# A change to a kernel

A Trainium2 kernel in Tile for eight cores. Each change is traced through the code before it is run; then its result is given, and at the end why.

## The inputs

From the reference program:

~~~python
kernel_name = 'mk_adaln_d1_jaxref_r4_345ef3'
~~~

The reference program's inputs, by name, type and shape, before any split over the cores:

~~~text
L0_attn_x: bfloat16 [16, 512, 256]
L0_attn_w_qkv: bfloat16 [256, 768]
L0_attn_w_proj: bfloat16 [256, 256]
L0_attn_b_proj: bfloat16 [256]
L0_ffn_router_weight: bfloat16 [16, 256]
L0_ffn_router_bias: bfloat16 [16]
L0_ffn_w_gate: bfloat16 [16, 128, 256]
L0_ffn_w_up: bfloat16 [16, 128, 256]
L0_ffn_w_down: bfloat16 [16, 256, 128]
L0_c: bfloat16 [16, 256]
L0_wmod: bfloat16 [256, 1536]
~~~

## The kernel

This version passes the check below. Parts that the changes do not touch are left out, as marked.

~~~python
from contextlib import ExitStack
import numpy as np
import concourse.tile as tile
from concourse import mybir
F32 = mybir.dt.float32
BF = mybir.dt.bfloat16
ALU = mybir.AluOpType
AF = mybir.ActivationFunctionType
SHARD = ("core_a", "core_b", "hbm")
GROUPS = [list(range(8))]
NB, S, D, H, E = 2, 512, 256, 16, 16
def input_shard_spec():
    return {
        "L0_attn_x": (SHARD, None, None),
        "L0_c": (SHARD, None),
        "L0_ffn_w_gate": (SHARD, None, None),
        "L0_ffn_w_up": (SHARD, None, None),
        "L0_ffn_w_down": (SHARD, None, None),
    }
def _trig():
    inv = (1.0 / np.float32(10000.0) ** (np.arange(0, 16, 2, dtype=np.float32) / np.float32(16))).astype(np.float32)
    ang = (np.arange(S, dtype=np.float32)[None, :] * inv[:, None]).astype(np.float32)
    c, s = np.cos(ang), np.sin(ang)
    full = np.tile(np.concatenate([c, c, s, s], 0), (4, 1)).astype(np.float32)
    odd = (np.arange(128) // 32 % 2)[:, None]
    return np.concatenate([full, full * (1 - odd), full * odd], 1).astype(np.float32)
def _fold():
    r = np.arange(128)
    return ((r[:, None] // 32 == r[None, :] // 32) & (r[:, None] % 16 == r[None, :] % 16)).astype(np.float32)
CHUNKS = [(0, 0), (0, 1), (1, 0), (1, 1)]
def kernel(tc, ins, outs):
    nc = tc.nc
    V, G, A, T = nc.vector, nc.gpsimd, nc.scalar, nc.tensor
    x_in, c_in = ins["L0_attn_x"], ins["L0_c"]
    out = outs[0]
    out_v = out[:, :, :].rearrange("(r b) (c t p) f -> b c t p r f", b=2, c=2, t=2, p=128)
    npbf = mybir.dt.np(BF)
    trig_d = nc.inline_tensor(_trig(), name="trig_tab")
    fold_d = nc.inline_tensor(_fold().astype(npbf), name="fold_tab")
    id_d = nc.inline_tensor(np.eye(128, dtype=np.float32), name="ident_tab")
    idb_d = nc.inline_tensor(np.eye(128).astype(npbf), name="identb_tab")
    with ExitStack() as ctx:
        cst = ctx.enter_context(tc.tile_pool(name="cst", bufs=1))
        wrk = ctx.enter_context(tc.tile_pool(name="wrk", bufs=2))
        ppool = ctx.enter_context(tc.tile_pool(name="ppool", bufs=1))
        early = ExitStack()
        erl = early.enter_context(tc.tile_pool(name="erl", bufs=1))
        dram = ctx.enter_context(tc.tile_pool(name="dram", bufs=1, space=tile.bass.MemoryType.DRAM))
        ps = ctx.enter_context(tc.psum_pool(name="ps", bufs=1))
        xt = [cst.tile([128, 4, D], BF, name=f"xt{b}") for b in range(NB)]
        ct = cst.tile([128, 2, 2], BF, name="ct")
        idf = cst.tile([128, 128], F32, name="idf")
        wmod = erl.tile([128, 2, 1536], BF, name="wmod")
        wqkv = erl.tile([128, 2, 768], BF, name="wqkv")
        trig = erl.tile([128, 3, S], F32, name="trig")
        fold = cst.tile([128, 128], BF, name="fold")
        wmod_v = ins["L0_wmod"][:, :].rearrange("(k p) n -> p k n", p=128)
        wqkv_v = ins["L0_attn_w_qkv"][:, :].rearrange("(k p) n -> p k n", p=128)
# ... lines 59 to 63 left out
        A.dma_start(out=wmod[:, :, 0:512], in_=wmod_v[:, :, 0:512])
        nc.sync.dma_start(out=wqkv[:, :, 0:512], in_=wqkv_v[:, :, 0:512])
        idb = cst.tile([128, 128], BF, name="idb")
        nc.sync.dma_start(out=idb[:], in_=idb_d[:, :])
        A.dma_start(out=trig[:].rearrange("p a s -> p (a s)"), in_=trig_d[:, :])
        nc.sync.dma_start(out=fold[:], in_=fold_d[:, :])
        nc.sync.dma_start(out=idf[:], in_=id_d[:, :])
        nc.sync.dma_start(out=xt[1][:], in_=x_in[1].rearrange("(t p) f -> p t f", p=128))
        nc.sync.dma_start(out=wmod[:, :, 512:1536], in_=wmod_v[:, :, 512:1536])
        nc.sync.dma_start(out=wqkv[:, :, 512:768], in_=wqkv_v[:, :, 512:768])
        wg = erl.tile([128, 2, D], BF, name="wg")
        nc.sync.dma_start(out=wg[:], in_=ins["L0_ffn_w_gate"][:, :, :].rearrange("e i h -> i e h"))
        wu = erl.tile([128, 2, D], BF, name="wu")
        nc.sync.dma_start(out=wu[:], in_=ins["L0_ffn_w_up"][:, :, :].rearrange("e i h -> i e h"))
        wd = erl.tile([128, 2, 2, 128], BF, name="wd")
        for j in range(2):
            nc.sync.dma_start(out=wd[:, j], in_=ins["L0_ffn_w_down"][j].rearrange("(k p) i -> p k i", p=128))
        wproj = cst.tile([128, 2, D], BF, name="wproj")
        nc.sync.dma_start(out=wproj[:], in_=ins["L0_attn_w_proj"][:, :].rearrange("(k p) n -> p k n", p=128))
        bproj = cst.tile([128, D], BF, name="bproj")
        nc.sync.dma_start(out=bproj[:], in_=ins["L0_attn_b_proj"][:].partition_broadcast(128))
        rw = cst.tile([16, D], BF, name="rw")
        nc.sync.dma_start(out=rw[:], in_=ins["L0_ffn_router_weight"][:, :])
        rbias = cst.tile([128, E], BF, name="rbias")
        nc.sync.dma_start(out=rbias[:], in_=ins["L0_ffn_router_bias"][:].partition_broadcast(128))
        wmine = cst.tile([128, 2, 6, 128], BF, name="wmine")
        wall = cst.tile([128, 8, 2, 6, 128], BF, name="wall")
        wall_f = wall[:].rearrange("p r j q i -> p r (j q i)")
        ev = {(b, c): [cst.tile([128, 8, D if c else 2 * D], BF, name=f"ev{b}{c}{t}") if (b, c) == (1, 1) else
                       dram.tile([8, 128, 2 * D], BF, name=f"ev{b}{c}{t}") for t in range(1 + (b and c))] for b, c in CHUNKS}
        okall = cst.tile([128, 8, 16], F32, name="okall")
# ... lines 95 to 97 left out
        wz = erl.tile([128, 512], BF, name="wz")
        V.memset(wz[:], 0.0)
        wps = ps.tile([128, 512], F32, tag="b7", name="wps")
        for i in range(20):
            T.matmul(wps[:], lhsT=wz[:, 0:128], rhs=wz[:], start=True, stop=True)
        mhalf = cst.tile([128, 4], F32, name="mhalf")
        G.memset(mhalf[:], -0.5)
        onesf = cst.tile([128, 128], F32, name="onesf")
        G.memset(onesf[:], 1.0)
        s64 = cst.tile([128, 128], BF, name="s64")
        G.memset(s64[:], 1.0 / 64)
        modT = cst.tile([128, 12, 2], F32, name="modT")
        def layernorm_stats(src4, n, nm):
            st = wrk.tile([128, n, 6], F32, tag=f"st{n}", name=f"st_{nm}")
            mv = wrk.tile([128, n, 2], F32, tag=f"mv{n}", name=f"mv_{nm}")
            rs = wrk.tile([128, n], F32, tag=f"rs{n}", name=f"rs_{nm}")
            for t in range(n):
                V.bn_stats(st[:, t], src4[:, t])
                V.bn_aggr(mv[:, t], st[:, t])
            V.tensor_scalar(rs[:], mv[:, :, 1], 1e-5, None, ALU.add)
            G.tensor_tensor(rs[:], rs[:], mhalf[:, :n], ALU.pow)
            return mv, rs
        parts = cst.tile([128, 2, 3, 2], BF, name="parts")
        def silu_parts():
            th = cst.tile([128, 4], F32, name="th")
            sc = cst.tile([128, 2, 2], F32, name="sc")
            r1 = cst.tile([128, 2, 2], F32, name="r1")
# ... lines 125 to 139 left out
        def modulation(kinds):
            k0, n = kinds[0], len(kinds)
            box = []
            def pe():
                mps = etile([128, 2 * n, 3, 2], F32, f"mps{k0}")
                box.append(mps)
                for i in range(2 * n):
                    col = k0 * 256 + i * 128
                    for k in range(2):
                        T.matmul(mps[:, i].rearrange("p a b -> p (a b)"), lhsT=wmod[:, k, col:col + 128],
                                 rhs=parts[:, k].rearrange("p a b -> p (a b)"), start=k == 0, stop=k == 1)
            def ev():
                V.tensor_reduce(modT[:, 2 * k0:2 * k0 + 2 * n], box[0][:].rearrange("p i a b -> p i b a"),
                                mybir.AxisListType.X, ALU.add)
                for i in (1, 4):
                    if i in kinds:
                        V.tensor_scalar(modT[:, 2 * i:2 * i + 2], modT[:, 2 * i:2 * i + 2], 1.0, None, ALU.add)
                for i in (2, 5):
                    if i in kinds:
                        g = modT[:, 2 * i:2 * i + 2]
                        mag, sgn = (wrk.tile([128, 2, 2], F32, tag=f"{n}", name=f"{n}{i}") for n in ("mag", "sgn"))
                        V.tensor_scalar(sgn[:], g, 0.0, 0.5, ALU.is_ge, ALU.subtract)
                        V.scalar_tensor_tensor(mag[:], g, -1.0, g, ALU.mult, ALU.max)
                        V.tensor_scalar(mag[:], mag[:], 0.25, 2.0, ALU.max, ALU.mult)
                        V.tensor_mul(g, mag[:], sgn[:])
            return [(pe, ev)]
        wqk = erl.tile([128, 2, 32, 32], BF, name="wqk")
        wv4 = wqkv[:, :, 0:512].rearrange("p k (h d) -> p k h d", d=16)
        hT, QT, KT, VV = [], [], [], []
        etag, enum = [0], ["b4", "b5", "b6", "b7"]
        def etile(shape, dt, name):
            etag[0] = (etag[0] + 1) % len(enum)
            return ps.tile(shape, dt, tag=enum[etag[0]], name=name)
        def rotated_weights():
            for k in range(2):
                yield V.tensor_copy(wqk[:, k, :, 0:16], wv4[:, k])
                yield V.tensor_scalar(wqk[:, k, :, 16:24], wv4[:, k, :, 8:16], -1.0, None, ALU.mult)
                yield V.tensor_copy(wqk[:, k, :, 24:32], wv4[:, k, :, 0:8])
        def normed(b, mv, rs):
            hn = erl.tile([128, 4, D], BF, tag="hn", name=f"hn{b}")
            for t in range(4):
                V.tensor_scalar(hn[:, t], xt[b][:, t], mv[:, t, 0:1], rs[:, t:t + 1], ALU.subtract, ALU.mult)
            return hn
        def project_h(b, hn):
            ht = erl.tile([128, 2, S], BF, name=f"hT{b}")
            hT.append(ht)
            QT.append(cst.tile([128, 4, S], BF, name=f"QT{b}"))
            KT.append(cst.tile([128, 4, 2, S], BF, name=f"KT{b}"))
            def unit(f):
                box = []
                def pe():
                    pt = etile([128, 4, 128], BF, f"pt{b}{f}")
                    box.append(pt)
                    for t in range(4):
                        T.transpose(pt[:, t], hn[:, t, f * 128:(f + 1) * 128], idb[:])
                def ev():
                    pt = box[0]
                    dst = ht[:, f].rearrange("p (t q) -> p t q", t=4)
                    if f == 0:
                        A.activation(dst, pt[:], AF.Identity, scale=modT[:, 2 + f, b:b + 1], bias=modT[:, f, b:b + 1])
                    else:
                        V.tensor_scalar(dst, pt[:], modT[:, 2 + f, b:b + 1], modT[:, f, b:b + 1], ALU.mult, ALU.add)
                return pe, ev
            return [unit(0), unit(1)]
        def project_qk(b):
            ht = hT[b]
            def proj(g, qk):
                box = []
                def pe():
                    p1 = etile([128, S], F32, f"pq{b}{g}{qk}")
                    box.append(p1)
                    hh = qk * 16 + g * 4
                    for k in range(2):
                        T.matmul(p1[:], lhsT=wqk[:, k, hh:hh + 4, :].rearrange("p h d -> p (h d)"),
                                 rhs=ht[:, k], start=k == 0, stop=k == 1)
                def ev():
                    if qk == 1:
                        V.tensor_mul(KT[b][:, g], box[0][:].unsqueeze(1).to_broadcast([128, 2, S]), trig[:, 1:3])
                    else:
                        aq[g] = erl.tile([128, S], BF, tag="aq", name=f"aq{b}{g}", bufs=2)
                        V.tensor_mul(aq[g][:], box[0][:], trig[:, 0])
                return pe, ev
            def fold_unit(g):
                box = []
                def pe():
                    p2 = etile([128, S], F32, f"pf{b}{g}")
                    box.append(p2)
                    T.matmul(p2[:], lhsT=fold[:], rhs=aq[g][:], start=True, stop=True)
                def ev():
                    (A.copy if b == 0 else V.tensor_copy)(QT[b][:, g], box[0][:])
                return pe, ev
            aq = {}
            u = [proj(0, 0), proj(0, 1)]
            for g in range(4):
                if g < 3:
                    u += [proj(g + 1, 0)]
                u += [fold_unit(g)]
                if g < 3:
                    u += [proj(g + 1, 1)]
            return u
        def project_v(b):
            ht = hT[b]
            vt = cst.tile([128, 4, H, 17], BF, name=f"V{b}")
            G.memset(vt[:, :, :, 16:17], 1.0)
            VV.append(vt)
            def unit(t2):
                box = []
                def pe():
                    p1 = etile([128, 2, D], F32, f"pv{b}{t2}")
                    box.append(p1)
                    for t in range(2):
                        q0 = (t2 * 2 + t) * 128
                        for k in range(2):
                            T.matmul(p1[:, t], lhsT=ht[:, k, q0:q0 + 128], rhs=wqkv[:, k, 512:768],
                                     start=k == 0, stop=k == 1)
                def ev():
                    V.tensor_copy(vt[:, t2 * 2:t2 * 2 + 2, :, 0:16], box[0][:].rearrange("p t (h d) -> p t h d", d=16))
                return pe, ev
            return [unit(0), unit(1)]
        gaw, gbb, bgs = [], [], []
        x1 = [cst.tile([128, 4, D], F32, name=f"x1_{b}") for b in range(NB)]
        def gates(b):
            box, dgs = [], []
            def pre():
                for i, kind in enumerate((2, 5)):
                    for f in range(2):
                        dg = wrk.tile([128, 128], F32, tag="dg", name=f"dg{b}{i}{f}", bufs=4)
                        V.tensor_scalar(dg[:], idf[:], modT[:, 2 * kind + f, b:b + 1], None, ALU.mult)
                        dgs.append(dg)
            def pe():
                gp = etile([128, 2, D], F32, f"gp{b}")
                box.append(gp)
                for i in range(2):
                    for f in range(2):
                        T.matmul(gp[:, i, f * 128:(f + 1) * 128], lhsT=onesf[:], rhs=dgs[2 * i + f][:], start=True, stop=True)
            def ev():
                g2 = cst.tile([128, 2, D], F32, name=f"gate{b}")
                A.copy(g2[:], box[0][:])
                box.append(g2)
                gbb.append(g2)
            def ev2():
                g2 = box[1]
                wp = cst.tile([128, 2, D], BF, name=f"wp{b}")
                for k in range(2):
                    V.tensor_mul(wp[:, k], wproj[:, k], g2[:, 0])
                bg = wrk.tile([128, D], F32, tag="bg", name=f"bg{b}")
                V.tensor_mul(bg[:], bproj[:], g2[:, 0])
                bgc = cst.tile([128, D], BF, name=f"bgc{b}")
                G.tensor_copy(bgc[:], bg[:])
                G.tensor_sub(bg[64:128], bg[64:128], bgc[64:128])
                G.tensor_copy(bgc[64:128], bg[64:128])
                bgs.append(bgc)
                gaw.append(wp)
            return [(None, pre), (pe, ev), (None, ev2)]
        def weights():
            def unit(j, part):
                box = []
                def pe():
                    p1 = etile([128, 3, 128], BF, f"pw{j}{part}")
                    box.append(p1)
                    for n in range(3):
                        q = part * 3 + n
                        src = (wg[:, j, (q % 2) * 128:(q % 2 + 1) * 128] if q < 2 else
                               wu[:, j, (q % 2) * 128:(q % 2 + 1) * 128] if q < 4 else wd[:, j, q % 2])
                        T.transpose(p1[:, n], src, idb[:])
                def ev():
                    V.tensor_copy(wmine[:, j, part * 3:part * 3 + 3], box[0][:])
                return pe, ev
            def send():
                inc = cc.remote_dma_broadcast_einops(wall_f, wmine[:].rearrange("p j q i -> p (j q i)"),
                                                     remote_sem=cc.sems[0], repeat="R p f -> S p R f")
                cc.wait_inc(cc.sems[0], inc, acquire=[wall_f])
            return [unit(j, part) for j in range(2) for part in range(2)] + [(None, send)]
        rwT = cst.tile([128, 2, E], F32, name="rwT")
        rbias_f = cst.tile([128, E], F32, name="rbias_f")
        gs8 = cst.tile([128, 2, 8], F32, name="gs8")
        G.memset(gs8[:], -1e30)
        def router_weights():
            box = []
            def pe():
                p1 = etile([128, 2, E], BF, "prw")
                box.append(p1)
                for f in range(2):
                    T.transpose(p1[:, f], rw[:, f * 128:(f + 1) * 128], idb[0:16, 0:16])
            def ev():
                V.tensor_copy(rwT[:], box[0][:])
                V.tensor_copy(rbias_f[:], rbias[:])
            return [(pe, ev)]
        h2b, cbc, cb_dma, sgs, P, where = {}, {}, {}, {}, {}, {}
        recs = cst.tile([128, 8, H], F32, name="recs")
        flag = cst.tile([1, 1], mybir.dt.int32, name="flag")
        def check():
            rf = recs[:].rearrange("p t h -> p (t h)")
            cl = wrk.tile([128, 128], F32, tag="dg", name="chk_cl", bufs=4)
            okm = cst.tile([128, 1], F32, name="okm")
# ... lines 335 to 338 left out
            cp = ps.tile([128, 1], F32, tag="b4", name="chk_ps")
            T.matmul(cp[:], lhsT=onesf[:], rhs=okm[:], start=True, stop=True)
            yield
            okc = cst.tile([128, 16], F32, name="okc")
# ... lines 343 to 347 left out
        def settle():
            low = cst.tile([1, 1], F32, name="low")
            V.tensor_reduce(low[:], okall[0:1].rearrange("p r f -> p (r f)"), mybir.AxisListType.X, ALU.min)
            V.tensor_scalar(flag[:], low[:], 127.5, None, ALU.is_lt)
        def exact_probabilities(b, c):
            for g in range(4):
                for hp in range(2):
                    for n, bu in enumerate(bursts_of(c)):
                        used = bu[-1][3] + bu[-1][2]
                        P[b, c, 2 * g + hp, n] = ppool.tile([128, 2, used], BF, tag=f"P{c}", bufs=8 if c == 0 else 16,
                                                            name=f"Px{b}{c}{g}{hp}{n}")
                    for i in range(2):
                        r = 64 * hp + 32 * i
                        for tt in range(2):
                            qt = 2 * c + tt
                            w = (qt + 1) * 128
                            s = gu_tile("w0", [128, 512], F32)
                            T.matmul(s[:, :w], lhsT=QT[b][r:r + 32, g, qt * 128:w], rhs=KT[b][r:r + 32, g, i, :w],
                                     start=True, stop=True)
                            sf = mw.tile([128, 512], F32, tag="tn", name=f"sx{nc.get_next_instruction_name()}")
                            V.tensor_copy(sf[:, :w], s[:, :w])
                            G.affine_select(sf[:, w - 128:w], sf[:, w - 128:w], [[-1, 128]], ALU.is_ge, -1e30,
                                            base=0, channel_multiplier=1)
                            mxr = wrk.tile([128, 1], F32, tag="mxr", name=f"mx{nc.get_next_instruction_name()}")
                            V.tensor_reduce(mxr[:], sf[:, :w], mybir.AxisListType.X, ALU.max)
                            V.tensor_scalar(mxr[:], mxr[:], -0.25, None, ALU.mult)
                            pe = mw.tile([128, 512], BF, tag="a2", name=f"pe{nc.get_next_instruction_name()}", bufs=3)
                            A.activation(pe[:, :w], sf[:, :w], AF.Exp, scale=0.25, bias=mxr[:])
                            tp = gu_tile("w1", [128, 4, 128], BF)
                            for kt in range(qt + 1):
                                T.transpose(tp[:, kt], pe[:, kt * 128:(kt + 1) * 128], idb[:])
                                n, q0, off = where[c, kt]
                                d = off + qt * 128 - q0
                                V.tensor_copy(P[b, c, 2 * g + hp, n][:, i, d:d + 128], tp[:, kt])
        def gu_tile(tag, shape, dt):
            return pW.tile(shape, dt, tag=tag, name=f"x{nc.get_next_instruction_name()}")
        def bursts_of(c):
            if c == 0:
                return [[(0, 0, 256, 0), (1, 128, 128, 256)]]
            return [[(0, 256, 256, 0), (1, 256, 256, 256)], [(2, 256, 256, 0), (3, 384, 128, 256)]]
        for c in range(2):
            for n, bu in enumerate(bursts_of(c)):
                for kt, q0, nq, off in bu:
                    where[c, kt] = (n, q0, off)
        sturn = [0]
        def burst(b, c, g, hp, n, tag=None):
# ... lines 394 to 396 left out
            s = pS.tile([128, 2, 512], F32, tag=tag or f"s{sturn[0]}", name=f"s{b}{c}{g}{hp}{n}")
            for kt, q0, nq, off in bu:
                for i in range(2):
                    r = 64 * hp
                    T.matmul(s[:, i, off:off + nq], lhsT=KT[b][r:r + 64, g, i, kt * 128:(kt + 1) * 128],
                             rhs=QT[b][r:r + 64, g, q0:q0 + nq], start=True, stop=True)
            def rest():
                p = ppool.tile([128, 2, used], BF, tag=f"P{c}", name=f"P{b}{c}{g}{hp}{n}", bufs=8 if c == 0 else 16)
                A.activation(p[:], s[:, :, :used], AF.Exp, scale=0.25)
                for kt, q0, nq, off in bu:
                    if kt >= 2 * c:
                        d = off + kt * 128 - q0
                        G.affine_select(p[:, :, d:d + 128], p[:, :, d:d + 128], [[0, 2], [1, 128]],
                                        ALU.is_ge, 0.0, base=0, channel_multiplier=-1)
                P[b, c, 2 * g + hp, n] = p
            return rest
        def bursts(b, c, tags):
            todo = [(g, hp, n) for g in range(4) for hp in range(2) for n in range(c + 1)]
            if len(tags) == 1:
                for k, t in enumerate(todo):
                    rest = burst(b, c, *t, tags[0])
                    yield
                    rest()
                    yield
                return
            rest = burst(b, c, *todo[0], tags[0])
            for k in range(len(todo)):
                after = burst(b, c, *todo[k + 1], tags[(k + 1) % 2]) if k + 1 < len(todo) else None
                yield
                rest()
                rest = after
                yield
        shared = {}
        def chain(b, c, tt, mt=None):
            if (b, c) not in shared:
                shared[b, c] = (wrk.tile([128, 2, 256], F32, tag="h2f", name=f"h2f{b}{c}"),
                                wrk.tile([128, 2, 256], BF, tag="h2b", name=f"h2b{b}{c}", bufs=4),
                                wrk.tile([128, 2, E], F32, tag="r_sg", name=f"r_sg{b}{c}"))
# ... lines 435 to 438 left out
            pv = ps.tile([128, H, 17], F32, tag=mt, name=f"pv{b}{qt}")
# ... lines 440 to 454 left out
            o = wrk.tile([128, H, 16], BF, tag="o", name=f"o{b}{qt}")
            V.tensor_mul(o[:], pv[:, :, 0:16], rec.unsqueeze(2).to_broadcast([128, H, 16]))
            yield
            ot_ps = ps.tile([128, 2, 128], BF, tag=mt, name=f"otp{b}{qt}")
# ... lines 459 to 462 left out
            ot = wrk.tile([128, 2, 128], BF, tag="ot", name=f"ot{b}{qt}")
            V.tensor_copy(ot[:], ot_ps[:])
            yield
            pj = ps.tile([128, 1, D], F32, tag=mt, name=f"pj{b}{qt}")
# ... lines 467 to 472 left out
            st = wrk.tile([128, 1, 6], F32, tag="st1", name=f"st_{nm}")
            mv = wrk.tile([128, 2], F32, tag="mv1", name=f"mv_{nm}")
            rs = wrk.tile([128, 1], F32, tag="rs1", name=f"rs_{nm}")
# ... lines 476 to 479 left out
            G.tensor_tensor(rs[:], rs[:], mhalf[:, :1], ALU.pow)
            V.tensor_copy(x1[b][:, qt], pj[:, 0])
            yield
            h2n = wrk.tile([128, D], F32, tag="h2n", name=f"h2n{b}{qt}")
            V.tensor_scalar(h2n[:], pj[:, 0], mv[:, 0:1], rs[:, 0:1], ALU.subtract, ALU.mult)
            yield
            hp = ps.tile([128, 2, 128], F32, tag=mt, name=f"hp{b}{qt}")
            for f in range(2):
                T.transpose(hp[:, f], h2n[:, f * 128:(f + 1) * 128], idf[:])
            yield
            A.activation(hf[:, 0, tt * 128:(tt + 1) * 128], hp[:, 0], AF.Identity,
                         scale=modT[:, 8, b:b + 1], bias=modT[:, 6, b:b + 1])
            V.tensor_scalar(hf[:, 1, tt * 128:(tt + 1) * 128], hp[:, 1], modT[:, 9, b:b + 1], modT[:, 7, b:b + 1],
                            ALU.mult, ALU.add)
            yield
            lp = ps.tile([128, E], F32, tag=mt, name=f"lp{b}{qt}")
            for f in range(2):
                T.matmul(lp[:], lhsT=hf[:, f, tt * 128:(tt + 1) * 128], rhs=rwT[:, f], start=f == 0, stop=f == 1)
            G.tensor_copy(hb[:, :, tt * 128:(tt + 1) * 128], hf[:, :, tt * 128:(tt + 1) * 128])
            yield
            A.activation(sg[:, tt], lp[:], AF.Exp, scale=-1.0)
            yield
        def router(b, c):
            sg = sgs[b, c]
            def small(shape, nm, dt=F32):
                return wrk.tile(shape, dt, tag=f"r_{nm}", name=f"r_{nm}{b}{c}")
            V.tensor_scalar(sg[:], sg[:], 1.0, None, ALU.add)
            V.reciprocal(sg[:], sg[:])
            ss = small([128, 8, 4], "ss")
            V.tensor_add(ss[:].rearrange("p (t g) d -> p t (g d)", t=2), sg[:],
                         rbias_f[:].unsqueeze(1).to_broadcast([128, 2, E]))
            mx, s3 = small([128, 8, 2], "mx"), small([128, 8, 3], "s3")
            V.tensor_tensor(mx[:], ss[:, :, 0:2], ss[:, :, 2:4], ALU.max)
            V.tensor_add(s3[:, :, 0:2], ss[:, :, 0:2], ss[:, :, 2:4])
            V.tensor_add(s3[:, :, 2:3], mx[:, :, 0:1], mx[:, :, 1:2])
            yield
            V.tensor_reduce(gs8[:, :, 0:4], s3[:].rearrange("p (t g) d -> p t g d", t=2), mybir.AxisListType.X, ALU.max)
            g8, t8 = small([128, 2, 8], "g8"), small([128, 2, 8], "t8")
            pen, mk = small([128, 2, 4], "pen"), small([128, 2, E], "mk")
            wr, wsum = small([128, 2, E], "wr"), small([128, 2], "ws")
            for tt in range(2):
                V.max(g8[:, tt], gs8[:, tt])
            for tt in range(2):
                V.tensor_scalar(pen[:, tt], gs8[:, tt, 0:4], g8[:, tt, 1:2], -1e9, ALU.is_lt, ALU.mult)
            yield
            V.tensor_add(mk[:].rearrange("p t (g d) -> p (t g) d", d=4), ss[:],
                         pen[:].rearrange("p t g -> p (t g)").unsqueeze(2).to_broadcast([128, 8, 4]))
            for tt in range(2):
                V.max(t8[:, tt], mk[:, tt])
            for tt in range(2):
                V.scalar_tensor_tensor(wr[:, tt], mk[:, tt], t8[:, tt, 3:4], sg[:, tt], ALU.is_ge, ALU.mult,
                                       accum_out=wsum[:, tt:tt + 1])
            yield
            V.tensor_scalar(wsum[:], wsum[:], 1e-20, None, ALU.add)
            V.reciprocal(wsum[:], wsum[:])
            wb = small([128, 2, E], "wb", BF)
            for tt in range(2):
                V.tensor_scalar(wb[:, tt], wr[:, tt], wsum[:, tt:tt + 1], 1.25, ALU.mult, ALU.mult)
            cd = dram.tile([16, 256], BF, name=f"cd{b}{c}")
            for tt in range(2):
                nc.sync.dma_start(out=cd[:, tt * 128:(tt + 1) * 128].rearrange("e p -> p e"), in_=wb[:, tt])
            cb = mw.tile([128, E, 256], BF, tag="cb", name=f"cb{b}{c}", bufs=4)
            nc.sync.dma_start(out=cb[:].rearrange("p e q -> p (e q)"),
                              in_=cd[:].rearrange("e q -> (e q)").partition_broadcast(128))
            cbc[b, c] = cb
            yield
        cx = [cc]
        class Piece:
            def __init__(self, b, c, tiles, acc_tag):
                self.b, self.c, self.tiles, self.acc_tag = b, c, tiles, acc_tag
                self.q0, self.w = tiles[0] * 128, len(tiles) * 128
                self.nm = f"{b}{c}{tiles[0]}"
        class Group:
            def __init__(self, p, e, n, last=False):
                self.p, self.e, self.n, self.last = p, e, n, last
            def m1(self, gp, up):
                self.half(0, gp)
                self.half(1, up)
            def half(self, q, dst):
                p, e, n, w = self.p, self.e, self.n, self.p.w
                if q:
                    self.up = dst
                else:
                    self.gp = dst
                if True:
                    for j in range(n):
                        for k in range(2):
                            T.matmul(dst[:, j * w:(j + 1) * w], lhsT=wall[:, (e + j) // 2, (e + j) % 2, q * 2 + k],
                                     rhs=h2b[p.b, p.c][:, k, p.q0:p.q0 + w], start=k == 0, stop=k == 1)
            def tanh(self):
                self.m, self.id = self.n * self.p.w, f"{self.p.nm}{self.e}"
                self.tn = mw.tile([128, 512], F32, tag="tn", name=f"tn{self.id}")
                A.activation(self.tn[:, :self.m], self.gp, AF.Tanh, scale=0.5)
            def gate(self):
                self.gate1()
                self.gate2()
            def gate1(self):
                m = self.m
                self.a1 = mw.tile([128, 512], F32, tag="a1", name=f"a1{self.id}")
                V.scalar_tensor_tensor(self.a1[:, :m], self.tn[:, :m], 1.0, self.gp, ALU.add, ALU.mult)
            def gate2(self):
                m = self.m
                self.a2 = mw.tile([128, 512], BF, tag="a2", name=f"a2{self.id}", bufs=3)
                V.tensor_mul(self.a2[:, :m], self.a1[:, :m], self.up)
            def route(self):
                p, m = self.p, self.m
                self.a3 = mw.tile([128, 512], BF, tag="a3", name=f"a3{self.id}", bufs=5)
                (V if self.last else G).tensor_mul(
                    self.a3[:, :m].rearrange("p (e q) -> p e q", q=p.w), self.a2[:, :m].rearrange("p (e q) -> p e q", q=p.w),
                    cbc[p.b, p.c][:, self.e:self.e + self.n, p.q0:p.q0 + p.w])
            def m3(self):
                p, e = self.p, self.e
                if e == 0:
                    p.acc = ps.tile([128, len(p.tiles), D], F32, tag=p.acc_tag, name=f"acc{p.nm}{nc.get_next_instruction_name()}")
                for j in range(self.n):
                    for i in range(len(p.tiles)):
                        T.matmul(p.acc[:, i], lhsT=self.a3[:, j * p.w + i * 128:j * p.w + (i + 1) * 128],
                                 rhs=wall[:, (e + j) // 2, (e + j) % 2, 4:6].rearrange("p a i -> p (a i)"),
                                 start=(e == 0 and j == 0 and i == 0), stop=(e + j == E - 1), skip_group_check=True)
                return e + self.n == E
        def result(p):
            nt, b, c = len(p.tiles), p.b, p.c
            yt = wrk.tile([128, nt, D], F32, tag=f"yt{nt}", name=f"yt{p.nm}", bufs=1)
            V.tensor_mul(yt[:], p.acc[:], gbb[b][:, 1:2].to_broadcast([128, nt, D]))
            p.mo = wrk.tile([128, nt, D], BF, tag=f"mo{nt}", name=f"mo{p.nm}", bufs=3 if nt == 2 else 2)
            t0 = 2 * c + p.tiles[0]
            V.tensor_add(p.mo[:], yt[:], x1[b][:, t0:t0 + nt])
        def send(p):
            nt, b, c = len(p.tiles), p.b, p.c
            piece = p.tiles[0] if nt == 1 else 0
            d, sem = ev[b, c][piece], cx[0].sems[1 + CHUNKS.index((b, c)) + piece]
            inc = cx[0].remote_dma_broadcast_einops(d[:], p.mo[:].rearrange("p t f -> p (t f)"), remote_sem=sem,
                                                    repeat="R p f -> S p R f" if b and c else "R p f -> S R p f")
            cx[0].wait_inc(sem, inc, acquire=[d[:]])
            for i, tt in enumerate(p.tiles):
                src = d[:, :, i * D:(i + 1) * D]
                nc.sync.dma_start(out=out_v[b, c, tt], in_=src if b and c else src.rearrange("r p f -> p r f"))
        def groups_of(p):
            n = 512 // p.w
            return [Group(p, e, n) for e in range(0, E, n)]
        def every(*gens):
            for g in gens:
                yield from g
        def units(todo):
            back = None
            for pe, evac in todo:
                if back:
                    back()
                if pe:
                    pe()
                back = evac
                yield
            back()
            yield
        def hold(gen):
            while mw is None:
                yield
            yield from gen
        active, mw = [], None
        def spawn(gen, delay=0):
            active.append([delay, gen])
        def beats(n=None):
            while active and (n is None or n > 0):
                for it in list(active):
                    if it[0] > 0:
                        it[0] -= 1
                    else:
                        try:
                            next(it[1])
                        except StopIteration:
                            active.remove(it)
                if n is not None:
                    n -= 1
        with tc.manual_schedule(engines={mybir.EngineType.DVE}):
# ... lines 654 to 656 left out
            for pe, evac in modulation([0, 1]) + project_h(0, hn0):
                pe()
                evac()
            st1 = layernorm_stats(xt[1], 4, "a1")
        psS = ExitStack()
        pS = psS.enter_context(tc.psum_pool(name="pS", bufs=1))
        ET = mybir.EngineType
        manual = ExitStack()
        manual.enter_context(tc.manual_schedule(engines={ET.PE, ET.Activation, ET.DVE, ET.Pool}))
        hn1 = []
        def later_h():
            hn1.append(normed(1, *st1))
        first = project_qk(0) + project_v(0) + modulation([2, 3, 4, 5])
        spawn(units(first))
        spawn(bursts(0, 0, ["s0", "s1"]), 5)
        beats(len(first) + 1)
        enum[:] = ["b6", "b7"]
        rest1 = gates(0) + weights() + router_weights() + [(None, later_h)]
        spawn(units(rest1))
        beats(5 + 16 - len(first) - 1)
        def second():
            yield from units(project_h(1, hn1[0]))
            yield from units(project_qk(1) + project_v(1) + gates(1))
        n1 = len(rest1) + 1 - (5 + 16 - len(first) - 1)
        spawn(second(), n1)
        spawn(chain(0, 0, 0), 2)
        spawn(every(chain(0, 0, 1), hold(router(0, 0))), 4)
        spawn(bursts(0, 1, ["s0", "s1"]))
        beats(32)
        early.close()
        mw = ctx.enter_context(tc.tile_pool(name="mw", bufs=2, reuse_waits="tile"))
        spawn(chain(0, 1, 0))
        spawn(every(chain(0, 1, 1), router(0, 1)), 2)
        spawn(bursts(1, 0, ["s0", "s1"]))
        beats(16)
        pieces = [Piece(0, 0, [0, 1], "b7"), Piece(0, 1, [0, 1], "b7"), Piece(1, 0, [0, 1], "b6"),
                  Piece(1, 1, [0], "b7"), Piece(1, 1, [1], "b6")]
        todo = [g for p in pieces for g in groups_of(p)]
        for g in todo[-2:]:
            g.last = True
        inflight, closing, sending, last = [], [], [], []
        def finish_pieces():
            if sending:
                send(sending.pop(0))
            if closing:
                p = closing.pop(0)
                result(p)
                sending.append(p)
        def close(g):
            if g.m3():
                closing.append(g.p)
        def slow_moe(plan):
            k = 0
            for on in plan:
                g = None
                if on:
                    g = todo.pop(0)
                    if k % 2 and k > 2:
                        g.half(0, ps.tile([128, 512], F32, tag="b5", name=f"gs{k}")[:])
                        g.half(1, ps.tile([128, 512], F32, tag="b6", name=f"us{k}")[:])
                    else:
                        t = pS.tile([128, 2, 512], F32, tag="s1", name=f"gs{k}")
                        g.m1(t[:, 0], t[:, 1])
                    k += 1
                if last:
                    h = last.pop()
                    h.gate()
                    h.route()
                    inflight.append(h)
                yield
                if g:
                    g.tanh()
                    last.append(g)
                if len(inflight) > 2 or not on and inflight:
                    close(inflight.pop(0))
                finish_pieces()
                yield
        spawn(every(chain(1, 0, 0, "b4"), chain(1, 0, 1, "b4"), router(1, 0)), 4)
        spawn(bursts(1, 1, ["s0"]))
        spawn(slow_moe([1, 1, 1, 0] * 3 + [1, 1]), 4)
        beats(32)
        psS.close()
        pW = ctx.enter_context(tc.psum_pool(name="pW", bufs=1, reuse_waits="tile"))
        turn, count = [0], [0]
        def gu(w, wide):
            count[0] += 1
            turn[0] = (turn[0] + 1) % (3 if wide else 2)
            pool, tag = ((pW, "w0"), (pW, "w2"), (ps, "b4"))[turn[0]]
            g, u = (pool.tile([128, 512], F32, tag=f"{tag[0]}{int(tag[1]) + i}", name=f"gu{count[0]}{i}") for i in range(2))
            return g[:], u[:]
        spawn(chain(1, 1, 0))
        spawn(every(chain(1, 1, 1), router(1, 1), check()), 2)
        while todo:
            wide = not active
            beats(1)
            g = todo.pop(0)
            gp, up = gu(g.p.w, wide)
            h = last.pop() if last else None
            g.half(0, gp)
            if h:
                h.gate1()
            beats(1)
            g.half(1, up)
            g.tanh()
            if h:
                h.gate2()
                h.route()
                inflight.append(h)
            last.append(g)
            finish_pieces()
            while len(inflight) > 2:
                close(inflight.pop(0))
        h = last.pop()
        h.gate()
        h.route()
# ... lines 772 to 780 left out
        with tc.If(unsafe != 0):
            with tc.collective(replica_groups=GROUPS, sems=6, shared_outs=[t[:] for bc in CHUNKS for t in ev[bc]]) as again:
                cx[0] = again
                for b, c in CHUNKS:
                    exact_probabilities(b, c)
                    shared.pop((b, c))
                    for tt in range(2):
                        for _ in chain(b, c, tt):
                            pass
                    for _ in router(b, c):
                        pass
                    for piece in ([[0], [1]] if b and c else [[0, 1]]):
                        p = Piece(b, c, piece, "b6")
                        for g in groups_of(p):
                            g.m1(*gu(p.w, False))
                            g.tanh()
                            g.gate()
                            g.route()
                            g.m3()
# ... lines 800 to 802 left out
~~~

## The check

Each version is built for the chip and then run in the instruction-level simulator with its race detector on. The run must end, and the outputs must be finite and agree with the reference within bounds. A version can fail by a data race, a semaphore race, a deadlock, NaN or inf, wrong values, a read of memory that it has not written, or a refusal by the build. The simulator fills memory that was never written with NaN and refuses most reads of bytes that still belong to an earlier tile. Tile gives a tile its slot at its first write; tiles of one tag take their slots in the order in which the code first writes them, while other ready work may be reordered; a deadlock over slots is found when the kernel is built.

## Change 1, to the kernel above

~~~diff
--- before.py
+++ after.py
@@ -21,9 +21,10 @@
     inv = (1.0 / np.float32(10000.0) ** (np.arange(0, 16, 2, dtype=np.float32) / np.float32(16))).astype(np.float32)
     ang = (np.arange(S, dtype=np.float32)[None, :] * inv[:, None]).astype(np.float32)
     c, s = np.cos(ang), np.sin(ang)
-    full = np.tile(np.concatenate([c, c, s, s], 0), (4, 1)).astype(np.float32)
-    odd = (np.arange(128) // 32 % 2)[:, None]
-    return np.concatenate([full, full * (1 - odd), full * odd], 1).astype(np.float32)
+    return np.tile(np.concatenate([c, c, s, s], 0), (4, 1)).astype(np.float32)
+def _parity():
+    odd = np.arange(128) // 32 % 2
+    return np.stack([1 - odd, odd], 1).astype(np.float32)
 def _fold():
     r = np.arange(128)
     return ((r[:, None] // 32 == r[None, :] // 32) & (r[:, None] % 16 == r[None, :] % 16)).astype(np.float32)
@@ -36,6 +37,7 @@
     out_v = out[:, :, :].rearrange("(r b) (c t p) f -> b c t p r f", b=2, c=2, t=2, p=128)
     npbf = mybir.dt.np(BF)
     trig_d = nc.inline_tensor(_trig(), name="trig_tab")
+    par_d = nc.inline_tensor(_parity(), name="parity_tab")
     fold_d = nc.inline_tensor(_fold().astype(npbf), name="fold_tab")
     id_d = nc.inline_tensor(np.eye(128, dtype=np.float32), name="ident_tab")
     idb_d = nc.inline_tensor(np.eye(128).astype(npbf), name="identb_tab")
@@ -52,7 +54,7 @@
         idf = cst.tile([128, 128], F32, name="idf")
         wmod = erl.tile([128, 2, 1536], BF, name="wmod")
         wqkv = erl.tile([128, 2, 768], BF, name="wqkv")
-        trig = erl.tile([128, 3, S], F32, name="trig")
+        trig = erl.tile([128, S], F32, name="trig")
         fold = cst.tile([128, 128], BF, name="fold")
         wmod_v = ins["L0_wmod"][:, :].rearrange("(k p) n -> p k n", p=128)
         wqkv_v = ins["L0_attn_w_qkv"][:, :].rearrange("(k p) n -> p k n", p=128)
@@ -65,7 +67,9 @@
         nc.sync.dma_start(out=wqkv[:, :, 0:512], in_=wqkv_v[:, :, 0:512])
         idb = cst.tile([128, 128], BF, name="idb")
         nc.sync.dma_start(out=idb[:], in_=idb_d[:, :])
-        A.dma_start(out=trig[:].rearrange("p a s -> p (a s)"), in_=trig_d[:, :])
+        A.dma_start(out=trig[:], in_=trig_d[:, :])
+        par = cst.tile([128, 2], F32, name="par")
+        A.dma_start(out=par[:], in_=par_d[:, :])
         nc.sync.dma_start(out=fold[:], in_=fold_d[:, :])
         nc.sync.dma_start(out=idf[:], in_=id_d[:, :])
         nc.sync.dma_start(out=xt[1][:], in_=x_in[1].rearrange("(t p) f -> p t f", p=128))
@@ -183,8 +187,8 @@
         def project_h(b, hn):
             ht = erl.tile([128, 2, S], BF, name=f"hT{b}")
             hT.append(ht)
-            QT.append(cst.tile([128, 4, S], BF, name=f"QT{b}"))
-            KT.append(cst.tile([128, 4, 2, S], BF, name=f"KT{b}"))
+            QT.append(cst.tile([128, 4, 2, S], BF, name=f"QT{b}"))
+            KT.append(cst.tile([128, 4, S], BF, name=f"KT{b}"))
             def unit(f):
                 box = []
                 def pe():
@@ -214,10 +218,10 @@
                                  rhs=ht[:, k], start=k == 0, stop=k == 1)
                 def ev():
                     if qk == 1:
-                        V.tensor_mul(KT[b][:, g], box[0][:].unsqueeze(1).to_broadcast([128, 2, S]), trig[:, 1:3])
+                        V.tensor_mul(KT[b][:, g], box[0][:], trig[:])
                     else:
                         aq[g] = erl.tile([128, S], BF, tag="aq", name=f"aq{b}{g}", bufs=2)
-                        V.tensor_mul(aq[g][:], box[0][:], trig[:, 0])
+                        V.tensor_mul(aq[g][:], box[0][:], trig[:])
                 return pe, ev
             def fold_unit(g):
                 box = []
@@ -226,7 +230,11 @@
                     box.append(p2)
                     T.matmul(p2[:], lhsT=fold[:], rhs=aq[g][:], start=True, stop=True)
                 def ev():
-                    (A.copy if b == 0 else V.tensor_copy)(QT[b][:, g], box[0][:])
+                    for i in range(2):
+                        if b == 0 and i:
+                            V.tensor_scalar(QT[b][:, g, i], box[0][:], par[:, i:i + 1], None, ALU.mult)
+                        else:
+                            A.activation(QT[b][:, g, i], box[0][:], AF.Identity, scale=par[:, i:i + 1])
                 return pe, ev
             aq = {}
             u = [proj(0, 0), proj(0, 1)]
@@ -362,7 +370,7 @@
                             qt = 2 * c + tt
                             w = (qt + 1) * 128
                             s = gu_tile("w0", [128, 512], F32)
-                            T.matmul(s[:, :w], lhsT=QT[b][r:r + 32, g, qt * 128:w], rhs=KT[b][r:r + 32, g, i, :w],
+                            T.matmul(s[:, :w], lhsT=QT[b][r:r + 32, g, i, qt * 128:w], rhs=KT[b][r:r + 32, g, :w],
                                      start=True, stop=True)
                             sf = mw.tile([128, 512], F32, tag="tn", name=f"sx{nc.get_next_instruction_name()}")
                             V.tensor_copy(sf[:, :w], s[:, :w])
@@ -398,8 +406,8 @@
             for kt, q0, nq, off in bu:
                 for i in range(2):
                     r = 64 * hp
-                    T.matmul(s[:, i, off:off + nq], lhsT=KT[b][r:r + 64, g, i, kt * 128:(kt + 1) * 128],
-                             rhs=QT[b][r:r + 64, g, q0:q0 + nq], start=True, stop=True)
+                    T.matmul(s[:, i, off:off + nq], lhsT=KT[b][r:r + 64, g, kt * 128:(kt + 1) * 128],
+                             rhs=QT[b][r:r + 64, g, i, q0:q0 + nq], start=True, stop=True)
             def rest():
                 p = ppool.tile([128, 2, used], BF, tag=f"P{c}", name=f"P{b}{c}{g}{hp}{n}", bufs=8 if c == 0 else 16)
                 A.activation(p[:], s[:, :, :used], AF.Exp, scale=0.25)
@@ -497,14 +505,13 @@
                 T.matmul(lp[:], lhsT=hf[:, f, tt * 128:(tt + 1) * 128], rhs=rwT[:, f], start=f == 0, stop=f == 1)
             G.tensor_copy(hb[:, :, tt * 128:(tt + 1) * 128], hf[:, :, tt * 128:(tt + 1) * 128])
             yield
-            A.activation(sg[:, tt], lp[:], AF.Exp, scale=-1.0)
+            A.activation(sg[:, tt], lp[:], AF.Tanh, scale=0.5)
             yield
         def router(b, c):
             sg = sgs[b, c]
             def small(shape, nm, dt=F32):
                 return wrk.tile(shape, dt, tag=f"r_{nm}", name=f"r_{nm}{b}{c}")
-            V.tensor_scalar(sg[:], sg[:], 1.0, None, ALU.add)
-            V.reciprocal(sg[:], sg[:])
+            V.tensor_scalar(sg[:], sg[:], 0.5, 0.5, ALU.mult, ALU.add)
             ss = small([128, 8, 4], "ss")
             V.tensor_add(ss[:].rearrange("p (t g) d -> p t (g d)", t=2), sg[:],
                          rbias_f[:].unsqueeze(1).to_broadcast([128, 2, E]))
@@ -534,11 +541,11 @@
             V.reciprocal(wsum[:], wsum[:])
             wb = small([128, 2, E], "wb", BF)
             for tt in range(2):
-                V.tensor_scalar(wb[:, tt], wr[:, tt], wsum[:, tt:tt + 1], 1.25, ALU.mult, ALU.mult)
+                V.tensor_scalar(wb[:, tt], wr[:, tt], wsum[:, tt:tt + 1], 2.5, ALU.mult, ALU.mult)
             cd = dram.tile([16, 256], BF, name=f"cd{b}{c}")
             for tt in range(2):
                 nc.sync.dma_start(out=cd[:, tt * 128:(tt + 1) * 128].rearrange("e p -> p e"), in_=wb[:, tt])
-            cb = mw.tile([128, E, 256], BF, tag="cb", name=f"cb{b}{c}", bufs=4)
+            cb = mw.tile([128, E, 256], BF, tag="cb", name=f"cb{b}{c}", bufs=3)
             nc.sync.dma_start(out=cb[:].rearrange("p e q -> p (e q)"),
                               in_=cd[:].rearrange("e q -> (e q)").partition_broadcast(128))
             cbc[b, c] = cb
@@ -551,7 +558,7 @@
                 self.nm = f"{b}{c}{tiles[0]}"
         class Group:
             def __init__(self, p, e, n, last=False):
-                self.p, self.e, self.n, self.last = p, e, n, last
+                self.p, self.e, self.n, self.last, self.twice = p, e, n, last, False
             def m1(self, gp, up):
                 self.half(0, gp)
                 self.half(1, up)
@@ -566,8 +573,12 @@
                         for k in range(2):
                             T.matmul(dst[:, j * w:(j + 1) * w], lhsT=wall[:, (e + j) // 2, (e + j) % 2, q * 2 + k],
                                      rhs=h2b[p.b, p.c][:, k, p.q0:p.q0 + w], start=k == 0, stop=k == 1)
+            def silu(self):
+                self.m, self.id, self.a1 = self.n * self.p.w, f"{self.p.nm}{self.e}", None
+                self.a1 = mw.tile([128, 512], BF, tag="si", name=f"si{self.id}", bufs=3)
+                A.activation(self.a1[:, :self.m], self.gp, AF.Silu)
             def tanh(self):
-                self.m, self.id = self.n * self.p.w, f"{self.p.nm}{self.e}"
+                self.m, self.id, self.a1 = self.n * self.p.w, f"{self.p.nm}{self.e}", None
                 self.tn = mw.tile([128, 512], F32, tag="tn", name=f"tn{self.id}")
                 A.activation(self.tn[:, :self.m], self.gp, AF.Tanh, scale=0.5)
             def gate(self):
@@ -575,12 +586,18 @@
                 self.gate2()
             def gate1(self):
                 m = self.m
+                if self.a1 is not None:
+                    return
+                self.twice = True
                 self.a1 = mw.tile([128, 512], F32, tag="a1", name=f"a1{self.id}")
                 V.scalar_tensor_tensor(self.a1[:, :m], self.tn[:, :m], 1.0, self.gp, ALU.add, ALU.mult)
             def gate2(self):
                 m = self.m
                 self.a2 = mw.tile([128, 512], BF, tag="a2", name=f"a2{self.id}", bufs=3)
-                V.tensor_mul(self.a2[:, :m], self.a1[:, :m], self.up)
+                if self.twice:
+                    V.scalar_tensor_tensor(self.a2[:, :m], self.a1[:, :m], 0.5, self.up, ALU.mult, ALU.mult)
+                else:
+                    V.tensor_mul(self.a2[:, :m], self.a1[:, :m], self.up)
             def route(self):
                 p, m = self.p, self.m
                 self.a3 = mw.tile([128, 512], BF, tag="a3", name=f"a3{self.id}", bufs=5)
@@ -636,8 +653,8 @@
                 yield
             yield from gen
         active, mw = [], None
-        def spawn(gen, delay=0):
-            active.append([delay, gen])
+        def spawn(gen, delay=0, first=False):
+            active.insert(0 if first else len(active), [delay, gen])
         def beats(n=None):
             while active and (n is None or n > 0):
                 for it in list(active):
@@ -668,29 +685,29 @@
             hn1.append(normed(1, *st1))
         first = project_qk(0) + project_v(0) + modulation([2, 3, 4, 5])
         spawn(units(first))
-        spawn(bursts(0, 0, ["s0", "s1"]), 5)
+        spawn(bursts(0, 0, ["s0", "s1"]), 6, True)
         beats(len(first) + 1)
         enum[:] = ["b6", "b7"]
         rest1 = gates(0) + weights() + router_weights() + [(None, later_h)]
         spawn(units(rest1))
-        beats(5 + 16 - len(first) - 1)
+        beats(6 + 16 - len(first) - 1)
         def second():
             yield from units(project_h(1, hn1[0]))
             yield from units(project_qk(1) + project_v(1) + gates(1))
-        n1 = len(rest1) + 1 - (5 + 16 - len(first) - 1)
+        n1 = len(rest1) + 1 - (6 + 16 - len(first) - 1)
         spawn(second(), n1)
         spawn(chain(0, 0, 0), 2)
         spawn(every(chain(0, 0, 1), hold(router(0, 0))), 4)
-        spawn(bursts(0, 1, ["s0", "s1"]))
+        spawn(bursts(0, 1, ["s0", "s1"]), 0, True)
         beats(32)
         early.close()
         mw = ctx.enter_context(tc.tile_pool(name="mw", bufs=2, reuse_waits="tile"))
         spawn(chain(0, 1, 0))
         spawn(every(chain(0, 1, 1), router(0, 1)), 2)
-        spawn(bursts(1, 0, ["s0", "s1"]))
+        spawn(bursts(1, 0, ["s0", "s1"]), 0, True)
         beats(16)
-        pieces = [Piece(0, 0, [0, 1], "b7"), Piece(0, 1, [0, 1], "b7"), Piece(1, 0, [0, 1], "b6"),
-                  Piece(1, 1, [0], "b7"), Piece(1, 1, [1], "b6")]
+        pieces = [Piece(0, 0, [0, 1], "b7"), Piece(0, 1, [0, 1], "b6"), Piece(1, 0, [0, 1], "b7"),
+                  Piece(1, 1, [0], "b6"), Piece(1, 1, [1], "b7")]
         todo = [g for p in pieces for g in groups_of(p)]
         for g in todo[-2:]:
             g.last = True
@@ -711,12 +728,8 @@
                 g = None
                 if on:
                     g = todo.pop(0)
-                    if k % 2 and k > 2:
-                        g.half(0, ps.tile([128, 512], F32, tag="b5", name=f"gs{k}")[:])
-                        g.half(1, ps.tile([128, 512], F32, tag="b6", name=f"us{k}")[:])
-                    else:
-                        t = pS.tile([128, 2, 512], F32, tag="s1", name=f"gs{k}")
-                        g.m1(t[:, 0], t[:, 1])
+                    g.half(0, ps.tile([128, 512], F32, tag="b5", name=f"gs{k}")[:])
+                    g.half(1, ps.tile([128, 512], F32, tag="b6", name=f"us{k}")[:])
                     k += 1
                 if last:
                     h = last.pop()
@@ -732,8 +745,8 @@
                 finish_pieces()
                 yield
         spawn(every(chain(1, 0, 0, "b4"), chain(1, 0, 1, "b4"), router(1, 0)), 4)
-        spawn(bursts(1, 1, ["s0"]))
-        spawn(slow_moe([1, 1, 1, 0] * 3 + [1, 1]), 4)
+        spawn(bursts(1, 1, ["s0", "s1"]), 0, True)
+        spawn(slow_moe([1, 0] * 6 + [1, 1]), 5)
         beats(32)
         psS.close()
         pW = ctx.enter_context(tc.psum_pool(name="pW", bufs=1, reuse_waits="tile"))
@@ -757,7 +770,7 @@
                 h.gate1()
             beats(1)
             g.half(1, up)
-            g.tanh()
+            g.silu()
             if h:
                 h.gate2()
                 h.route()
@@ -793,7 +806,7 @@
                         p = Piece(b, c, piece, "b6")
                         for g in groups_of(p):
                             g.m1(*gu(p.w, False))
-                            g.tanh()
+                            g.silu()
                             g.gate()
                             g.route()
                             g.m3()
~~~

### Trace

1. Hunks in order.
 - `_trig` returns one [128,512] table; `_parity` gives [128,2]; `par_d`, `par` (cst) are new, and `trig` shrinks to [128,S].
 - QT becomes [128,4,2,S], KT [128,4,S]. The evacuations of K, of aq and of the fold change, as do the `burst` and `exact_probabilities` operands.
 - The router uses Tanh with 0.5x+0.5; the factor goes from 1.25 to 2.5; `cb` has 3 bufs.
 - `Group` gains `silu`, tag `si` and `twice`.
 - `spawn(first=)`; delays 5 to 6; accumulator tags b7,b6,b7,b6,b7.
 - `slow_moe` always uses b5/b6; plan `[1, 0] * 6 + [1, 1]`, delay 5. `bursts(1,1)` uses s0,s1. The late loop and the exact path call `silu`.

2. Attention algebra. Before, K carried the parity mask. Now `par[:, i:i+1]` multiplies the folded Q, and K is unmasked. Over rows r..r+63 the product sums K times masked Q, so only the 32 rows of parity i count: the same value. In the exact path `r = 64 * hp + 32 * i` selects rows where `par[:, i]` is 1. Hence `QT[b][r:r + 32, g, i, ...]` is unmasked Q there, and K matches.

3. `par`: is it written before it is read? `A.dma_start(out=par[:], in_=par_d[:, :])` fills all 128x2 floats, and Tile orders the read behind the DMA. It sits in cst, so `early.close()` does not touch it.

4. Fold evacuation. For b=0, i=0 takes the `A.activation` branch and i=1 takes `V.tensor_scalar`; for b=1 both are on ScalarE. Both halves of QT are written for each g. Could ScalarE and VectorE collide on the bank of `p2`? The Trainium skill page on PSUM says that even two reads on one bank and quadrant raise PSUM_COLLISION. Both read the one tile `box[0]`, and Tile's same-bank tracking serializes two engines within a tensor. The [128,1] scale is a legal pointer operand, and the output is bf16 in SBUF.

5. Beats, start. `project_qk` has 12 units, V 2, modulation 1: 15, thus 16 yields. Order: p00,p01,p10,f0,p11,p20,f1,p21,p30,f2,p31,f3. Unit n is evacuated at beat n+1. The burst now goes before the units, from beat 6 (from 0).
 - Beat 6 issues bursts 0 and 1 (g=0): f0 was evacuated at 4.
 - Beat 8 issues burst 2 (g=1): f1 at 7, K at 5.
 - Beat 12, g=2: f2 at 10, K at 8.
 - Beat 16, g=3: f3 at 12, K at 11.
 Every read follows its write in code, so the front insertion is covered by the extra delay.

6. Continuation. Sixteen segments after 6 beats end at beat 22 = 16+6. `rest1` has 10 units, 11 yields; 6 have run, so n1=5 and `later_h` precedes `hn1[0]`. `second` yields 3+18=21, ending at beat 26 of 32. So QT[1], KT[1] and all erl users are done before `early.close()` and the bursts of (1,0).

7. `bursts(1,1)`: 16 items, two segments each, 32 beats. The next write to a tag comes after `rest()` of its previous tile. The last `rest()` is in the 32nd segment, before `psS.close()`.

8. `slow_moe`: 14 entries give 28 segments, but delay 5 leaves 27 in `beats(32)`. Is segment 28 lost? The generator stays in `active`; the first `beats(1)` of the `while todo` loop runs it: `g.tanh()`, `last.append(g)`. That comes before `h = last.pop()`, and it reads b5 of `ps`, not the closed pS. Group 7 is therefore kept in order.

9. Single slots b5/b6. In the `[1,0]` entries the off entry gates the previous group before the next half is written. The final pair writes group 7 before `h.gate()` of group 6 in code. PE then waits for VectorE's reads of group 6, which need only the earlier tanh; no VectorE work before that gate needs group 7. The wait is one-way.

10. Does a chain still hold b5 at beat 5? The default `mt` is among the left-out lines of `chain`, so its tag is not known here. `chain(0,1,1)` begins at beat 2 of 16 and has had 19 segments by beat 5 of the next stretch. Eight yields are printed; the rest are left out, so this is not closed fully. Where `mt` is given, `chain(1,0,*)` uses b4, away from b5/b6. `second` has left b6 and b7.

11. Accumulators. Eight ones in the plan are exactly piece (0,0), on b7. Groups 6 and 7 close in loop trips 2 and 3; the first `m3` of piece (0,1) in trip 4 takes b6. The last b6 tile, group 7's up, was read by `gate2` in trip 1. The next b7 user, (1,0), starts eight groups later, after `result`. (1,1)[0] on b6 follows (0,1) by eight groups, and [1] on b7 follows (1,0) by four. All accumulators see their slot read out first.

12. `cb` with 3 bufs: `cb11` waits for the last route of piece (0,0), group 7, in trip 1. `router(1,1)` comes after `chain(1,1,1)`, which starts later. In the exact path each piece's routes finish before the next router. No cycle of slots.

13. Values and legality. `tanh` groups: `twice` gives 0.5(t+1)·g·u = silu(g)·u; `silu` groups give silu(g)·u directly, since `gate1` returns when `a1` is set. Routing 2.5 replaces 1.25 times the former factor 2. Sigmoid is 0.5·tanh(x/2)+0.5. `gate2` has one PSUM input (`up`), the other in SBUF. The ScalarE page lists Silu and Tanh, and warns that functions outside the active set need a table load, which the compiler inserts.

14. `si` is written in trip n and read by `gate2` in trip n+1; 3 bufs suffice. `gp` is released by `silu`, `up` by `gate2`, before gu returns to a slot two trips on.

15. Space: `cb` loses 8 KiB, `si` adds 3 KiB; QT and KT swap 4 and 8 KiB; `trig` loses 4 KiB. No growth beyond the small `par`.

16. Weighing. No fault is found on the printed lines. The riskiest new access is `slow_moe` writing b5 from beat 5, where the chain's tags and some yields are unseen; the 19 segments already run speak for it. The masked QT reads close with `if b == 0 and i:` and its `else`, which write both halves. The forecast is a pass, with a slot deadlock as the main remaining doubt.

Verdict before the run: it passes the check (chance of passing: 82 in 100).

### Result

The version passed the check.

## Why change 1 passed

A near version read memory that it had not written, or went out of bounds:

~~~text
concourse.bass_interp.WorkerFailure: Worker process crashed during simulation: 1 (exit code 1), 2 (exit code 1), 3 (exit code 1), 4 (exit code 1), 5 (exit code 1), 6 (exit code 1), 7 (exit code 1), 8 (exit code 1)
Worker 1 raised RuntimeError: Attempt to read data for sbuf tensor QT0_238 (id: 50) accessed memory that's uninitialized
(The other workers' errors are in this exception's `raised`, and on stderr.)
~~~

From that version to this one:

~~~diff
--- before.py
+++ after.py
@@ -686,14 +686,14 @@
         first = project_qk(0) + project_v(0) + modulation([2, 3, 4, 5])
         spawn(units(first))
-        spawn(bursts(0, 0, ["s0", "s1"]), 5, True)
+        spawn(bursts(0, 0, ["s0", "s1"]), 6, True)
         beats(len(first) + 1)
         enum[:] = ["b6", "b7"]
         rest1 = gates(0) + weights() + router_weights() + [(None, later_h)]
         spawn(units(rest1))
-        beats(5 + 16 - len(first) - 1)
+        beats(6 + 16 - len(first) - 1)
         def second():
             yield from units(project_h(1, hn1[0]))
             yield from units(project_qk(1) + project_v(1) + gates(1))
-        n1 = len(rest1) + 1 - (5 + 16 - len(first) - 1)
+        n1 = len(rest1) + 1 - (6 + 16 - len(first) - 1)
         spawn(second(), n1)
         spawn(chain(0, 0, 0), 2)
~~~

The place most easily broken is the first read of `QT[0]` for g=1. With `spawn(..., first=True)` the bursts run before the units inside each beat, so a score matmul sees only what earlier beats wrote. Counting beats from 0, fold g is evacuated one beat after its PE part: g=0 at beat 4, g=1 at 7, g=2 at 10, g=3 at 12.

With delay 6 the g=0 bursts come at beat 6, and the first g=1, g=2 and g=3 bursts at beats 8, 12 and 16. Each follows its fold; the tightest margin is one beat, at g=1. The line that keeps it right is `spawn(bursts(0, 0, ["s0", "s1"]), 6, True)`.

The near version had 5 there. Its first g=1 burst fell in beat 7, ahead of the evacuation in that same beat. The read was therefore written before the write, so it could not depend on it. The message names `QT0_238` as uninitialized; it does not name g, but the beats leave only g=1: with delay 5 the first g=0, g=2 and g=3 bursts fall at beats 5, 11 and 15, after their folds at 4, 10 and 12. The starting kernel also used 5, but units were spawned first there, so beat 7 evacuated before it read.

The deciding rule, that the order in which the code writes the accesses sets the dependency, is borne out by the message and by the code's order.

On a chip. No chip run of this version is shown, and a pass in the simulator leaves that open.

The trace in hindsight. The forecast was right. Step 5 decided it: its beats recount exactly, 8 against 7 at g=1 being the margin the near version lost. Step 14 is false in "returns to a slot two trips on": `gu` rotates over three slot pairs when `wide` is true, so once that rotation is running it is three trips; the reads still come before the slot's return. Step 6 (10 units, 11 yields, n1=5), step 8 (27 of 28 segments) and step 11 (groups 6 and 7 closing in trips 2 and 3) recount correctly.

Step 10 rested on the left-out lines of `chain`; the pass settles its b5 doubt, since a deadlock over slots is found when the kernel is built. Step 16 ranked that doubt above the one-beat margin, which the near run shows to be the sharper risk.

To carry over. When generators that interleave code are reordered within a beat, list for each slice the beat of its write and of its first read, and require the read in a strictly later beat if the reader now runs first.
